# A change to a kernel

A Trainium2 kernel in raw Bass. Each change is traced through the code before it is run; then its result is given, and at the end why.

## The inputs

From the reference program:

~~~python
kernel_name = 'mk_perceiver_d2_seqx_r4_09e98b'
~~~

The reference program's inputs, by name, type and shape:

~~~text
x: float32 [8, 64, 256]
ctx_1024: float32 [8, 1024, 256]
fside_Bx16xSxS2_0: float32 [8, 16, 64, 1024]
L0_xattn_Wq: float32 [256, 256]
L0_xattn_Wk: float32 [256, 256]
L0_xattn_Wv: float32 [256, 256]
L0_xattn_Wo: float32 [256, 256]
L0_xattn_W1: float32 [1024, 256]
L0_xattn_b1: float32 [1024]
L0_xattn_W2: float32 [256, 1024]
L0_xattn_b2: float32 [256]
L0_xattn_g1: float32 [256]
L0_xattn_be1: float32 [256]
L0_xattn_g2: float32 [256]
L0_xattn_be2: float32 [256]
L0_attn_Ww: float32 [256, 256]
L0_attn_Wr: float32 [256, 256]
L0_attn_decay: float32 [4]
L0_attn_log_alpha: float32 [4]
L0_ffn_Wg: float32 [8, 256, 1024]
L0_ffn_Wu: float32 [8, 256, 1024]
L0_ffn_Wd: float32 [8, 1024, 256]
L1_xattn_Wq: float32 [256, 1024]
L1_xattn_Wkv: float32 [256, 2048]
L1_xattn_Wout: float32 [1024, 256]
L1_xattn_bout: float32 [256]
L1_attn_W_qkv: float32 [768, 256]
L1_attn_W_proj: float32 [256, 256]
L1_attn_b_proj: float32 [256]
L1_attn_ln_gamma: float32 [256]
L1_attn_ln_beta: float32 [256]
L1_attn_spatial_centers: float32 [256, 2]
L1_ffn_Wr: float32 [8, 256]
L1_ffn_br: float32 [8]
L1_ffn_W1: float32 [8, 1024, 256]
L1_ffn_b1: float32 [8, 1024]
L1_ffn_W2: float32 [8, 256, 1024]
L1_ffn_b2: float32 [8, 256]
~~~

## The kernel

This version passes the check below. Parts that the changes do not touch are left out, as marked.

~~~python
import numpy as np
import concourse.bass as bass
from concourse import mybir
from concourse.alu_op_type import AluOpType as ALU
F32 = mybir.dt.float32
F32R = mybir.dt.float32r
ACT = mybir.ActivationFunctionType
AX = mybir.AxisListType
P = 128
B, S, D = 8, 64, 256
TOK = B * S
NT = TOK // P
KC = D // P
KEYS = 1024
KT = KEYS // P
H, DK = 16, 16
FF, FC = 1024, 8
# ... lines 18 to 20 left out
MH, MD = 4, 64
# ... lines 22 to 27 left out
def const_layout():
# ... lines 29 to 57 left out
    at, where, cols = 0, {}, []
# ... lines 59 to 67 left out
TILES = [("T", 6, 1), ("T", 6, 0), ("K", 2), ("K", 3), ("T", 7, 1), ("T", 7, 0), ("T", 0, 1), ("T", 0, 0),
# ... lines 69 to 78 left out
class Chain:
    def __init__(self, eng, sem):
        self.eng, self.sem, self.base, self.n = eng, sem, 0, 0
    def add(self, ins):
# ... lines 83 to 86 left out
    def step(self, ins):
        self.add(ins)
        self.sync()
    def enter(self, i, per):
        self.before, self.per = self.base + self.n, per
# ... lines 92 to 95 left out
def perceiver(nc, A, out):
    sems = {}
    def sem(name):
        if name not in sems:
            sems[name] = nc.alloc_semaphore(name)
        return sems[name]
# ... lines 102 to 104 left out
    x_tok = sb("x_tok", NT, D)
    xn_tok = sb("xn_tok", NT, D)
    y_tok = sb("y_tok", NT, D)
    tmp_tok = sb("tmp_tok", NT, D)
    xnT = sb("xnT", KC, TOK)
    aT = sb("aT", KC, TOK)
# ... lines 111 to 118 left out
    PS = nc.alloc_psum_tensor("PS", [P, 8, 512], F32)
    def C(name):
        a, b = CONST_AT[name]
        return consts[:, a:b]
    class Carve:
        def __init__(self, at=0):
# ... lines 125 to 143 left out
    def bank(n, k=1):
        return PS[:, n:n + k, :].rearrange("p a b -> p (a b)")
    def bcast(ap, axis, shape):
        return ap.unsqueeze(axis).to_broadcast([ap.shape[0], *shape])
# ... lines 148 to 160 left out
    ca.at = after_w
# ... lines 162 to 180 left out
    MT, IT, T, TT, CT, X = (cb(MH, NT, P) for _ in range(6))
    vb, vnew = cb(NT, D), cb(NT, D)
    rkT, wkT = cb(KC, TOK), cb(KC, B, S)
    ssq, rinvB = cb(NT * MH), cb(NT * MH)
    cc = Carve(cb.at)
    CW = 6 * P
    stage = [cc(FC, CW) for _ in range(2)]
    cc = Carve(0)
    w_h, w_l = carve_r(cc, "w_h", 4, CW), carve_r(cc, "w_l", 4, CW)
    h_h, h_l = carve_r(cc, "h_h", 4, TOK), carve_r(cc, "h_l", 4, TOK)
    sg, hm = cc(2, TOK), cc(2, TOK)
    assert cc.at <= cb.at
    cd = Carve()
    U = cd(KC, XH, TOK)
    wv1, wo1 = cd(KC, FF), cd(FC, D)
    after_wo1 = cd.at
    wq1, wkT1 = cd(KC, FF), cd(FC, D)
    hT_flat = hT[:].rearrange("p a b -> p (a b)")
    ctxT1 = [cd(KC, KEYS), hT_flat[:, 0:KC * KEYS].rearrange("p (k n) -> p k n", k=KC)]
    ctxG = [cd(GRP, D), hT_flat[:, KC * KEYS:].rearrange("p (g n) -> p g n", g=GRP)]
    Ub = cd(KC, GRP, P)
    after_ub = cd.at
    Ub0 = [Ub[:, 0], tmp_tok[:].rearrange("p a b -> p (a b)").rearrange("p (g n) -> p g n", g=GRP)]
    Z, PTx = cd(2, 4, P), cd(2, 4, P)
# ... lines 205 to 220 stand in the diff
    wf1 = [wblk[:, j, 0:KC * FF].rearrange("p (k n) -> p k n", k=KC) for j in range(3)]
    wf2 = [wblk[:, j, KC * FF:KC * FF + FC * D].rearrange("p (k n) -> p k n", k=FC) for j in range(3)]
    bf1 = [wblk[:, j, KC * FF + FC * D:] for j in range(3)]
    wrt, b2f = cf(KC, NEXP), cf(D)
    logit, eq8, oh8 = cf(NT, NEXP), cf(NT, NEXP), cf(NT, NEXP)
    top = cf(NT)
    ohT8 = cf(TOK)
    over, blocks8 = cf(NEXP, NT), cf(NEXP)
    ends3, ends, starts3, starts = cf(NEXP, NEXP), cf(NEXP), cf(NEXP, NEXP), cf(NEXP)
    ended, owner, owner_row = cf(NB, NEXP), cf(NB), cf(NB)
# ... lines 231 to 233 left out
    placeT = cf(TOK)
    xg = cf(KC, P)
    hb = cf(FC, P)
    xn_h, xn_l = carve_r(cf, "xn_h", NT, D), carve_r(cf, "xn_l", NT, D)
    pick = carve_r(cf, "pick", 3, NT, P)
    pickT = carve_r(cf, "pickT", 3, TOK)
    yb_h, yb_l = carve_r(cf, "yb_h", D), carve_r(cf, "yb_l", D)
    rows = nc.alloc_sbuf_tensor_at("rows", [P, NB], mybir.dt.int32, offset=arena_base + 4 * cf.at)
    cf(NB)
    def ln_stats(dve, ch, src, tiles):
        for t in tiles:
            ch.add(dve.bn_stats(stats[:, t, :], src[:, t, :]))
    def ln_dve(dve, ch, k, src, dst, signal=None):
# ... lines 247 to 262 left out
    def tr_pe(pe, k, src, b0=0):
        for t in range(NT):
            pe.wait_ge(sem("tr_src"), NT * (k - 1) + t + 1)
            for kc in range(KC):
                last = pe.transpose(PS[:, b0 + kc, t * P:(t + 1) * P],
                                    src[:, t, kc * P:(kc + 1) * P], C("ident"))
                if t == NT - 1:
                    last.then_inc(sem("tr_ps"), 1)
    def tr_dve(dve, k, dst, b0=0, affine=None):
        dve.wait_ge(sem("tr_ps"), 2 * k - 1)
        if affine:
            dve.tensor_scalar(dst[:, 0], bank(b0), cols[:, 0:1], cols[:, 2:3], ALU.mult,
                              ALU.add).then_inc(sem("tr_sb"), 1)
        else:
            dve.tensor_copy(dst[:, 0], bank(b0)).then_inc(sem("tr_sb"), 1)
    def tr_act(act, k, dst, b0=0, affine=None):
        act.wait_ge(sem("tr_ps"), 2 * k)
        if affine:
            act.activation(dst[:, 1], bank(b0 + 1), ACT.Identity, scale=cols[:, 1:2],
                           bias=cols[:, 3:4]).then_inc(sem("tr_sb"), 1)
        else:
            act.copy(dst[:, 1], bank(b0 + 1)).then_inc(sem("tr_sb"), 1)
    def split_act(act, k, b0=0):
        act.wait_ge(sem("tr_ps"), 2 * k)
        for kc in range(KC):
            act.copy(xnT_h[:, kc], bank(b0 + kc)).then_inc(sem("tr_h"), 1)
    def split_dve(dve, n, b0=0):
        for kc in range(KC):
            dve.wait_ge(sem("tr_h"), 2 * n + kc - 1)
# ... lines 292 to 297 left out
    def tok_mm(pe, lhsT, rhs, b0, s, n=D):
        kk = lhsT.shape[1]
        for t in range(NT):
            for k in range(kk):
                last = pe.matmul(PS[:, b0 + t // 2, (t % 2) * D:(t % 2) * D + n],
                                 lhsT[:, k, t * P:(t + 1) * P], rhs[:, k, 0:n],
                                 start=k == 0, stop=k == kk - 1)
            if t % 2:
                last.then_inc(s, 1)
    def two(ap, i):
        return ap[:, 2 * i:2 * i + 2, :].rearrange("p a b -> p (a b)")
# ... lines 309 to 314 left out
    with nc.Block() as block:
        @block.sync
        def _(sp):
            sp.dma_start(x_tok[:], A["x"].rearrange("(t p) d -> p t d", p=P)).then_inc(sem("in_x"), 16)
            sp.dma_start(consts[:], A["consts"]).then_inc(sem("in_const"), 16)
            def w_in(dst, src, s):
                sp.dma_start(dst, src.rearrange("(k p) n -> p k n", p=P)).then_inc(sem(s), 16)
# ... lines 322 to 324 left out
            def context_in(b, first=False):
                if not first:
                    sp.wait_ge(sem("a_cl"), b * 2)
# ... lines 328 to 330 left out
            def bias_in(b, u, first=False):
                if not first:
                    sp.wait_ge(sem("a_tps0"), b * 8 + u - 7)
# ... lines 334 to 349 left out
            sp.wait_ge(sem("a_wkv"), 1)
            w_in(wo0, A["wo0"], "in_wo0")
            sp.wait_ge(sem("a_ot"), 2 * B + 1)
# ... lines 353 to 356 left out
            sp.wait_ge(sem("a2_o"), 2)
            with sp.Fori(0, NEXP // 2) as i:
                for e2 in range(2):
                    sp.wait_ge(sem("c_wl"), i * 16 + 8 * e2 + 8)
                    settle(sp)
                    sp.dma_start(stage[e2], A["wall"][bass.ds(i * 2 + e2, 1)].rearrange("a p c n -> p (a c) n"))\
                      .then_inc(sem(f"c_w{e2}"), 16)
            sp.wait_ge(sem("c_dn"), 4 + 8 * NEXP)
            w_in(wq1, A["wq1"], "in_wq1")
            w_in(wkT1, A["wkT1"], "in_wk1")
            w_in(wv1, A["wv1"], "in_wvo1")
            w_in(wo1, A["wo1"], "in_wvo1")
            with sp.Fori(0, B // 2) as i:
                for j in range(2):
                    b = i * 2 + j
                    sp.wait_ge(sem("d_sim"), b * 2 + 1)
                    settle(sp)
                    sp.dma_start(ctxT1[j], A["ctxT"][bass.ds(b, 1)].rearrange("a (k p) n -> p (a k) n", p=P))\
                      .then_inc(sem(f"d_ctxT{j}"), 16)
                    sp.wait_ge(sem("d_w"), b * 4 + 1)
# ... lines 377 to 383 stand in the diff
            w_in(wrt, A["wrt"], "in_wrt")
            sp.dma_start(b2f[0:NEXP], A["b2f"]).then_inc(sem("in_wrt"), 16)
            sp.wait_ge(sem("x_tok"), 6)
            sp.dma_start(out.rearrange("(t p) d -> p t d", p=P), x_tok[:]).then_inc(sem("stored"), 16)
            sp.wait_ge(sem("stored"), 16)
        @block.gpsimd
        def _(pool):
            def context(b, i, first=False):
                pool.wait_ge(sem("a_ctx_in"), b * 16 + 16)
                if not first:
                    pool.wait_ge(sem("a_vps"), b * 4 - 4)
                    settle(pool)
                for ki in range(KC):
                    pool.tensor_copy(ctx_h[i][:, ki], ctxT0[:, ki]).then_inc(sem("a_ch"), 1)
                context_low(b, i)
            def context_low(b, i):
                for ki in range(KC):
                    pool.wait_ge(sem("a_ch"), b * 2 + ki + 1)
                    pool.tensor_tensor(ctx_l[i][:, ki], ctxT0[:, ki], wide(ctx_h[i][:, ki]), ALU.subtract)\
                        .then_inc(sem("a_cl"), 1)
            def queries(b, i):
                for part, z in ((q_h, qz_h), (q_l, qz_l)):
                    pool.tensor_tensor(z[i][:], bcast(wide(part[:, :, bass.ds(b * S, S)]), 2, (KC, 2, S)),
                                       bcast(bcast(C("half2"), 1, (KC, 2)), 3, (KC, 2, S)), ALU.mult)\
# ... lines 408 to 422 left out
            pool.wait_ge(sem("d_ue0"), 2 * FC)
            def grouped(i, j):
                b = i * 2 + j
                pool.wait_ge(sem("d_sim"), b * 2 + 1)
                settle(pool)
                pool.tensor_copy(Ub0[j].rearrange("p g (h i) -> p g h i", i=GI),
                                 U[:, 0, :, bass.ds(b * S, S)].rearrange("p h (g i) -> p g h i", i=GI))\
                    .then_inc(sem("d_ub0"), 1)
            pool.wait_ge(sem("d_ub0"), 1)
            grouped(0, 1)
            with pool.Fori(1, B // 2) as i:
# ... lines 434 to 441 stand in the diff
                        pool.wait_ge(sem("e_y"), 1)
                    else:
                        pool.wait_ge(sem("e_yown"), 4 * i + n)
                    pool.tensor_tensor(pair(y_tok, i), pair(y_tok, i), vec(v), ALU.mult if n == 0 else ALU.add)\
                        .then_inc(sem("e_yown"), 1)
                pool.wait_ge(sem("e_yown"), 4 * i + 3)
                pool.tensor_tensor(pair(x_tok, i), pair(x_tok, i), pair(y_tok, i), ALU.add)\
                    .then_inc(sem("e_yown"), 1)
            pool.wait_ge(sem("f_rows"), 1)
            for k in range(NB):
                if k >= 3:
                    pool.wait_ge(sem("f_dn"), k - 2)
                pool.indirect_dma_start(wblk[:, k % 3, :], None, A["wf"],
                                        bass.IndirectOffsetOnAxis(ap=rows[:, k:k + 1], axis=0))\
                    .then_inc(sem(f"f_w{k % 3}"), 16)
        @block.tensor
        def _(pe):
# ... lines 459 to 463 left out
            tr_pe(pe, 1, xn_tok)
            pe.wait_ge(sem("in_wq0"), 16)
            pe.wait_ge(sem("tr_sb"), 2)
# ... lines 467 to 471 left out
            def tile_free(b, *tile, first=False, last_batch=False, tail=False):
                at, early = TILES.index(tile), False
                while True:
                    at -= 3
                    if at < 0:
                        if early:
                            return
                        at, early = at + len(TILES), True
# ... lines 480 to 510 left out
            def scores(b, i, p):
                if p % 2 == 0:
                    pe.wait_ge(sem("a_kl"), b * 4 + p + 2)
                if p == 0:
                    pe.wait_ge(sem("a_qz"), b * 2 + 2)
                pe.wait_ge(sem("a_z"), b * 8 + 2 * p + 2)
                kc = p // 2
                for half in range(2):
                    c = slice(half * 512, (half + 1) * 512)
                    for n, (q, k) in enumerate(((qz_h, kT_h), (qz_h, kT_l), (qz_l, kT_h))):
                        for j2 in range(2):
                            j = 2 * (p % 2) + j2
                            r = slice(32 * j, 32 * j + 32)
                            last = pe.matmul(bank(2 * j2 + half), q[i][r, kc].rearrange("p a b -> p (a b)"),
                                             k[r, kc, c], start=n == 0, stop=n == 2)
                            if half and n == 2:
                                last.then_inc(sem("a_s"), 1)
# ... lines 528 to 536 left out
            def weighted(b, kc):
                if kc == 0:
                    pe.wait_ge(sem("a_vev"), b * 4 + 4)
                for g in range(2):
                    pe.wait_ge(sem(f"a_tev{g}"), b * 8 + 4 * kc + 4)
                pe.wait_ge(sem("a_ot"), b * 2 + kc + 1)
                for kt in range(KT):
                    for j in range(4):
                        pe.matmul(PS[32 * j:32 * j + 32, 7, 0:P],
                                  v0[:, kt, kc * P + 32 * j:kc * P + 32 * j + 32],
                                  pT[:, j, kt, :], start=kt == 0, stop=kt == KT - 1)
                pe.wait_ge(sem("a_rl"), b * 2 + kc + 1)
                for j in range(4):
                    last = pe.matmul(PS[32 * j:32 * j + 32, 7, P:P + S], rdiag[:, j, :], C("pick64"),
                                     start=True, stop=True)
                last.then_inc(sem("a_pv"), 1)
# ... lines 553 to 605 left out
            tok_mm(pe, aT, wo0, 0, sem("a2_o"))
            tr_pe(pe, 2, tmp_tok, 4)
            pe.wait_ge(sem("in_w12"), 32)
            pe.wait_ge(sem("tr_sb"), 4)
# ... lines 610 to 617 left out
            tok_mm(pe, hT, w2_0, 4, sem("a2_y"))
            tr_pe(pe, 3, xn_tok)
            pe.wait_ge(sem("in_wwr"), 32)
            pe.wait_ge(sem("tr_sb"), 6)
            tok_mm(pe, xnT, ww, 2, sem("b_v"))
            tr_pe(pe, 4, tmp_tok, 4)
            pe.wait_ge(sem("tr_sb"), 8)
# ... lines 625 to 671 left out
            pe.wait_ge(sem("tr_sb"), 10)
            tok_mm(pe, aT, wr, 2, sem("b_out"))
            tr_pe(pe, 6, xn_tok)
            pe.wait_ge(sem("tr_l"), 2)
            def down(i, s, start=False, stop=False):
                pe.wait_ge(sem("c_hl"), i * 16 + s + 1)
                for t in range(NT):
                    tk = slice(t * P, (t + 1) * P)
# ... lines 680 to 702 left out
            pe.wait_ge(sem("tr_sb"), 12)
# ... lines 704 to 713 left out
            for c in range(FC):
# ... lines 715 to 717 left out
                for dc in range(KC):
                    for h2 in range(2):
                        if c:
                            pe.wait_ge(sem(f"d_ue{dc}"), 2 * (c - 1) + h2 + 1)
                        r = slice(64 * h2, 64 * h2 + 64)
                        pe.matmul(bank(2 + 2 * h2 + dc), wkT1[r, c, dc * P:(dc + 1) * P], qs1[r, c % 2, :],
                                  start=True, stop=True).then_inc(sem(f"d_u{dc}"), 1)
# ... lines 725 to 738 left out
            def sums(i, j):
# ... lines 740 to 746 left out
                for hf in range(2):
                    pe.wait_ge(sem("d_te"), b * 2 + hf + 1)
                    for dc in range(KC):
                        pe.wait_ge(sem(f"d_we{dc}"), b * 2 + hf + 1)
# ... lines 751 to 767 left out
            for c in range(FC):
                if c >= 2:
                    pe.wait_ge(sem("d_oe"), c - 1)
                for ki in range(KC):
                    for h2 in range(2):
                        last = pe.matmul(PS[64 * h2:64 * h2 + 64, c % 2, :],
                                         wv1[:, ki, (2 * c + h2) * XD:(2 * c + h2 + 1) * XD],
                                         U[:, ki, 2 * c + h2, :], start=ki == 0, stop=ki == KC - 1)
                last.then_inc(sem("d_o"), 1)
            pe.wait_ge(sem("d_oe"), FC)
            tok_mm(pe, hT, wo1, 2, sem("d_out"))
# ... lines 779 to 826 stand in the diff
                    last = pe.matmul(PS[:, 2, t * NEXP:(t + 1) * NEXP], xnT[:, ki, t * P:(t + 1) * P],
                                     wrt[:, ki, :], start=ki == 0, stop=ki == KC - 1)
            last.then_inc(sem("f_log"), 1)
            pe.wait_ge(sem("f_oh8"), 1)
            counts = lambda a, b: PS[:, 4, a * NEXP:b * NEXP]
            chose = lambda a, b: oh8[:, a:b, :].rearrange("p t e -> p (t e)")
            pe.matmul(counts(0, NT + 1), zero8, C("column")[:, 0:(NT + 1) * NEXP], start=True, stop=False)
            pe.matmul(counts(0, NT), C("earlier"), chose(0, NT), start=False, stop=False)
            for back in range(1, NT + 1):
                last = pe.matmul(counts(back, NT + 1), C("ones"), chose(0, NT + 1 - back), start=False,
                                 stop=back == NT)
            last.then_inc(sem("f_count"), 1)
            for t in range(NT):
                last = pe.transpose(PS[0:NEXP, 3, t * P:(t + 1) * P], oh8[:, t, :], C("ident"))
            last.then_inc(sem("f_oht"), 1)
            def gather(k, j):
                pe.wait_ge(sem("f_pick"), k + 1)
                for kc in range(KC):
                    for t in range(NT):
                        for part in (xn_h, xn_l):
                            last = pe.matmul(PS[:, 0, kc * P:(kc + 1) * P], part[:, t, kc * P:(kc + 1) * P],
# ... lines 848 to 859 left out
            def step(i, j, first=False, last_step=False):
                k = i * 3 + j
                pe.wait_ge(sem(f"f_w{j}"), i * 16 + 16)
                pe.wait_ge(sem("f_xg"), k + 1)
                for c in range(FC):
                    for ki in range(KC):
                        last = pe.matmul(PS[:, 1 + c // 4, (c % 4) * P:(c % 4 + 1) * P],
                                         wf1[j][:, ki, c * P:(c + 1) * P], xg[:, ki, :],
                                         start=ki == 0, stop=ki == KC - 1)
                    if c % 4 == 3:
                        last.then_inc(sem("f_upd" if c // 4 else "f_upa"), 1)
                if not first:
                    scatter(k - 1, (j + 2) % 3)
                if not last_step:
                    gather(k + 1, (j + 1) % 3)
                for c in range(FC):
                    pe.wait_ge(sem("f_hd" if c // 4 else "f_ha"), k * 4 + c % 4 + 1)
                    last = pe.matmul(PS[:, 5, 0:D], hb[:, c, :], wf2[j][:, c, :], start=c == 0, stop=c == FC - 1)
                last.then_inc(sem("f_dn"), 1)
# ... lines 879 to 897 left out
        def _(act):
            act.sem_inc(sem("d_we1"), 2)
            ln_act(act, 1)
            def context(ki):
                act.wait_ge(sem("a_ctx_in"), 16)
                act.copy(ctx_h[0][:, ki], ctxT0[:, ki]).then_inc(sem("a_ch"), 1)
            tr_act(act, 1, xnT)
            act.wait_ge(sem("in_wkv0"), 32)
            act.copy(wk_h[:], wk0).then_inc(sem("a_wkvh"), 1)
            act.copy(wv_h[:], wv0).then_inc(sem("a_wkvh"), 1)
            context(0)
            context(1)
            for mo in range(KC):
                act.wait_ge(sem("a_qps"), mo + 1)
                act.mul(qT0[:, mo], bank(2 + mo), DK ** -0.5).then_inc(sem("a_qsb"), 1)
            for mo in range(KC):
                act.wait_ge(sem("a_qsb"), mo + 1)
                act.copy(q_h[:, mo], qT0[:, mo]).then_inc(sem("a_qh"), 1)
# ... lines 916 to 923 left out
            def exps(b, u):
                act.wait_ge(sem("a_z"), b * 8 + u + 3)
                act.activation(ring[:, u, :], ring[:, u, :], ACT.Exp, bias=nmax0[:, u:u + 1], scale=-1.0,
                               accum_out=rsum0[:, u:u + 1]).then_inc(sem("a_exp"), 1)
# ... lines 928 to 975 left out
            act.activation(ed, dec, ACT.Exp, scale=-1.0).then_inc(sem("b_functions"), 1)
            act.wait_ge(sem("b_arguments"), 1)
            act.activation(lg, small[:, 56:60], ACT.Ln).then_inc(sem("b_functions"), 1)
            act.activation(alpha, lal, ACT.Exp).then_inc(sem("b_functions"), 1)
# ... lines 980 to 994 left out
            for i in range(2):
                act.wait_ge(sem("b_v"), i + 1)
                act.copy(two(vb, i), bank(2 + i)).then_inc(sem("b_copied"), 1)
            act.wait_ge(sem("tr_ps"), 8)
            act.copy(rkT[:, 1], bank(5))
            act.copy(wkT[:, 1, :, 1:S], bank(5).rearrange("p (b s) -> p b s", b=B)[:, :, 0:S - 1])\
               .then_inc(sem("tr_sb"), 1)
            for h in range(MH):
                act.wait_ge(sem("b_gram"), h + 1)
                act.copy(IT[:, h].rearrange("p a b -> p (a b)"), bank(4 + h)).then_inc(sem("b_copied"), 1)
            for k in range(1, LEVELS):
                for h in range(MH):
                    act.wait_ge(sem("b_x"), 4 * (k - 1) + h + 1)
                    act.copy(X[:, h].rearrange("p a b -> p (a b)"), bank(h)).then_inc(sem("b_xsb"), 1)
            for i in range(2):
                act.wait_ge(sem("b_vn"), i + 1)
                act.copy(two(vnew, i), bank(4 + i)).then_inc(sem("b_vnsb"), 1)
            tr_act(act, 5, aT)
            ln_act(act, 5)
            def weights(i, s):
# ... lines 1015 to 1017 left out
                act.copy(w_h[:, s % 4, :], stage[s // 8 % 2][:, s % 8, :]).then_inc(sem("c_wh"), 1)
            def experts(i, last_two=False):
                for s in range(16):
# ... lines 1021 to 1026 left out
                    act.copy(h_h[:, s % 4, :], hm[:, s % 2, :]).then_inc(sem("c_hh"), 1)
# ... lines 1028 to 1035 left out
            def queries(c):
# ... lines 1037 to 1040 left out
                act.mul(qs1[:, c % 2, :], bank(c % 2), XD ** -0.5).then_inc(sem("d_qs"), 1)
            queries(0)
            for c in range(FC):
                if c + 1 < FC:
                    queries(c + 1)
                for h2 in range(2):
                    act.wait_ge(sem("d_u1"), 2 * c + h2 + 1)
                    act.copy(U[:, 1, 2 * c + h2, :], bank(3 + 2 * h2)).then_inc(sem("d_ue1"), 1)
            act.wait_ge(sem("d_ue0"), 2 * FC)
            act.copy(Ub0[0].rearrange("p g (h i) -> p g h i", i=GI),
                     U[:, 0, :, 0:S].rearrange("p h (g i) -> p g h i", i=GI)).then_inc(sem("d_ub0"), 1)
            def exps(b):
                for hf in range(2):
                    act.wait_ge(sem("d_z"), b * 2 + hf + 3)
                    for g in range(4):
                        last = act.activation(Z[:, hf, g, :], Z[:, hf, g, :], ACT.Exp, bias=mx1[:, hf, g:g + 1],
                                              scale=-1.0, accum_out=rs1[:, hf, g:g + 1])
                    last.then_inc(sem("d_e"), 1)
            def transposed(b):
                for hf in range(2):
                    act.wait_ge(sem("d_t"), b * 2 + hf + 3)
                    act.copy(PTx[:, hf].rearrange("p a b -> p (a b)"), bank(2 + hf)).then_inc(sem("d_te"), 1)
            def summed(b):
                for hf in range(2):
                    act.wait_ge(sem("d_w"), b * 4 + hf * 2 + 7)
                    act.copy(U[:, 1, :, bass.ds(b * S + hf * 32, 32)].rearrange("p h (g i) -> p g h i", g=4),
                             PS[:, 5 + 2 * hf, :].rearrange("p (g h i) -> p g h i", g=4, h=XH))\
                       .then_inc(sem("d_we1"), 1)
            exps(0)
            with act.Fori(1, B) as b:
                transposed(b - 1)
                exps(b)
                summed(b - 1)
            transposed(B - 1)
            summed(B - 1)
            for c in range(FC):
                act.wait_ge(sem("d_o"), c + 1)
                act.copy(hT[:, c, :], bank(c % 2)).then_inc(sem("d_oe"), 1)
# ... lines 1079 to 1116 stand in the diff
            act.copy(ohT8[0:NEXP], PS[0:NEXP, 3, :]).then_inc(sem("f_ohs"), 1)
            def tokens(k):
                act.wait_ge(sem("f_x"), k + 1)
                act.copy(xg.rearrange("p a b -> p (a b)"), PS[:, 0, 0:KC * P]).then_inc(sem("f_xg"), 1)
            def result(k):
                act.wait_ge(sem("f_dn"), k + 1)
                act.copy(yb_h[:], PS[:, 5, 0:D]).then_inc(sem("f_yh"), 1)
            def step(i, j, first=False, last_step=False):
                k = i * 3 + j
                if not first:
                    result(k - 1)
                act.wait_ge(sem(f"f_w{j}"), i * 16 + 16)
                act.wait_ge(sem("f_upa"), k + 1)
                for c in range(4):
                    act.activation(hb[:, c, :], PS[:, 1, c * P:(c + 1) * P], ACT.Relu, bias=bf1[j][:, c:c + 1])\
                       .then_inc(sem("f_ha"), 1)
                if not last_step:
                    tokens(k + 1)
            tokens(0)
            act.wait_ge(sem("f_place"), 1)
            act.copy(placeT, bank(4)).then_inc(sem("f_placeT"), 1)
# ... lines 1138 to 1147 left out
        def _(dve):
            ch = Chain(dve, sem("dve_own"))
# ... lines 1150 to 1159 left out
            ln_dve(dve, ch, 1, x_tok, xn_tok, sem("tr_src"))
            tr_dve(dve, 1, xnT)
            def key(b, n):
                c = slice((n % 2) * 512, (n % 2 + 1) * 512)
                dve.wait_ge(sem("a_kh"), b * 4 + n + 1)
                dve.tensor_tensor(kT_l[:, n // 2, c], bank(tile_bank("K", n)), wide(kT_h[:, n // 2, c]),
                                  ALU.subtract).then_inc(sem("a_kl"), 1)
# ... lines 1167 to 1171 left out
            def inverse(b, kc):
                dve.wait_ge(sem("a_exp"), b * 8 + 4 * kc + 4)
                ch.step(dve.reciprocal(rinv0, rsum0[:, 4 * kc:4 * kc + 4]))
                dve.tensor_tensor(rdiag, bcast(rinv0, 2, (4, 32)), bcast(C("pair32"), 1, (4, 32)),
                                  ALU.mult).then_inc(sem("a_rl"), 1)
            def outputs(b, kc):
                dve.wait_ge(sem("a_pv"), b * 2 + kc + 1)
                ch.step(dve.tensor_scalar(osel, PS[:, 7, 0:S], C("half2")[:, 0:1], None, ALU.mult))
                ch.step(dve.scalar_tensor_tensor(osel2, PS[:, 7, S:2 * S], C("half2")[:, 1:2], osel,
                                                 ALU.mult, ALU.add))
                dve.tensor_tensor(aT[:, kc, bass.ds(b * S, S)], osel2, PS[:, 7, P:P + S], ALU.mult)\
                   .then_inc(sem("a_ot"), 1)
            def scores(b, u, settled):
                dve.wait_ge(sem("a_s"), b * 8 + u + 1)
                dve.wait_ge(sem(f"a_bias_in{u}"), b * 16 + 16)
                if not settled:
                    settle(dve)
                dve.tensor_tensor_reduce(out=ring[:, u, :], in0=bank(2 * (u % 2), 2), in1=ring[:, u, :],
                                         scale=-1.0, scalar=3e38, op0=ALU.add, op1=ALU.min,
                                         accum_out=nmax0[:, u:u + 1]).then_inc(sem("a_z"), 1)
# ... lines 1192 to 1227 left out
            dve.tensor_tensor(wk_l[:], wk0, wide(wk_h[:]), ALU.subtract).then_inc(sem("a_wkv"), 1)
            dve.tensor_tensor(wv_l[:], wv0, wide(wv_h[:]), ALU.subtract).then_inc(sem("a_wkv"), 1)
            for mo in range(KC):
                dve.wait_ge(sem("a_qh"), mo + 1)
# ... lines 1232 to 1255 left out
            ln_dve(dve, ch, 2, y_tok, tmp_tok, sem("tr_src"))
# ... lines 1257 to 1284 left out
            dve.sem_inc(sem("x_tok"), 1)
            ln_stats(dve, ch, x_tok, range(NT))
            ln_dve(dve, ch, 4, x_tok, xn_tok, sem("tr_src"))
            tr_dve(dve, 3, xnT)
            heads = lambda ap: ap[:].rearrange("p t (h d) -> p (t h) d", h=MH)
            dve.wait_ge(sem("tr_src"), 3 * NT)
            ch.step(dve.tensor_tensor(tmp_tok[:], xn_tok[:], xn_tok[:], ALU.mult))
            dve.reduce_sum(ssq, heads(tmp_tok), axis=AX.X).then_inc(sem("b_arguments"), 1)
# ... lines 1293 to 1295 left out
            dve.tensor_tensor(heads(tmp_tok), heads(xn_tok), bcast(rinvB, 2, (NT * MH, MD)), ALU.mult)\
               .then_inc(sem("tr_src"), NT)
            dve.wait_ge(sem("tr_ps"), 7)
            ch.add(dve.tensor_copy(rkT[:, 0], bank(4)))
            dve.tensor_copy(wkT[:, 0, :, 1:S], bank(4).rearrange("p (b s) -> p b s", b=B)[:, :, 0:S - 1])\
               .then_inc(sem("tr_sb"), 1)
            tiles = lambda ap: bcast(ap, 1, (NT, P))
            for h in range(MH):
# ... lines 1304 to 1307 left out
                ch.add(dve.tensor_tensor(T[:, h], tiles(C("ident")), T[:, h], ALU.subtract))
                ch.step(dve.tensor_tensor(TT[:, h], MT[:, h], tiles(C("up0")), ALU.mult))
                ch.add(dve.tensor_tensor(TT[:, h], tiles(C("ident")), TT[:, h], ALU.subtract))
                dve.tensor_tensor(CT[:, h], MT[:, h], tiles(C("up1")), ALU.mult).then_inc(sem("b_ct"), 1)
            for k in range(1, LEVELS):
                for h in range(MH):
# ... lines 1314 to 1316 left out
                    if k == LEVELS - 1:
                        dve.tensor_tensor(TT[:, h], TT[:, h], new_tt, ALU.subtract).then_inc(sem("b_inv"), 1)
# ... lines 1319 to 1323 left out
            for h in range(MH):
                dve.wait_ge(sem("b_copied"), 3 + h)
                dve.tensor_tensor(IT[:, h], IT[:, h], tiles(decayed[:, h, :]), ALU.mult).then_inc(sem("b_inv"), 1)
            dve.wait_ge(sem("b_functions"), 3)
            for i in range(2):
                dve.wait_ge(sem("b_o"), i + 1)
                dve.tensor_tensor(pair(tmp_tok, i).rearrange("p t (h d) -> p t h d", h=MH),
                                  PS[:, 6 + i, :].rearrange("p (t h d) -> p t h d", t=2, h=MH),
                                  bcast(bcast(small[:, 52:56], 1, (2, MH)), 3, (2, MH, MD)), ALU.mult)\
                   .then_inc(sem("tr_src"), 2)
# ... lines 1334 to 1340 left out
            dve.sem_inc(sem("x_tok"), 1)
            ln_dve(dve, ch, 5, x_tok, xn_tok, sem("tr_src"))
            def weights(i, s):
                dve.wait_ge(sem("c_wh"), i * 16 + s + 1)
                dve.tensor_tensor(w_l[:, s % 4, :], stage[s // 8 % 2][:, s % 8, :], wide(w_h[:, s % 4, :]),
                                  ALU.subtract).then_inc(sem("c_wl"), 1)
# ... lines 1347 to 1367 left out
            dve.sem_inc(sem("x_tok"), 1)
            ln_stats(dve, ch, x_tok, range(NT))
            ln_dve(dve, ch, 6, x_tok, xn_tok, sem("tr_src"))
            tr_dve(dve, 7, xnT)
            for c in range(FC):
                for h2 in range(2):
                    dve.wait_ge(sem("d_u0"), 2 * c + h2 + 1)
                    dve.tensor_copy(U[:, 0, 2 * c + h2, :], bank(2 + 2 * h2)).then_inc(sem("d_ue0"), 1)
# ... lines 1376 to 1380 left out
            def scores(b):
                for hf in range(2):
                    dve.wait_ge(sem("d_sim"), b * 2 + hf + 4)
                    dve.wait_ge(sem("d_t"), b * 2 + hf + 1)
                    settle(dve)
                    for g in range(4):
                        last = dve.tensor_tensor_reduce(out=Z[:, hf, g, :], in0=PS[:, hf, g * P:(g + 1) * P],
                                                        in1=C("group"), scale=-1.0, scalar=3e38, op0=ALU.add,
                                                        op1=ALU.min, accum_out=mx1[:, hf, g:g + 1])
                    last.then_inc(sem("d_z"), 1)
# ... lines 1391 to 1403 left out
            dve.wait_ge(sem("d_ue1"), 2 * FC)
            grouped(0)
            scores(0)
            grouped(1)
            probabilities(0)
            with dve.Fori(1, B - 1) as b:
                ch.enter(b - 1, 2)
                scores(b)
# ... lines 1412 to 1415 left out
            scores(B - 1)
            probabilities(B - 1)
            summed(B - 2)
            summed(B - 1)
            ch.step(dve.tensor_tensor(pair(x_tok, 0), pair(x_tok, 0), vec(V_BOUT), ALU.add))
            ch.step(dve.tensor_tensor(pair(x_tok, 1), pair(x_tok, 1), vec(V_BOUT), ALU.add))
            for i in range(2):
                dve.wait_ge(sem("d_out"), i + 1)
                ch.step(dve.tensor_tensor(two(x_tok, i), bank(2 + i), two(x_tok, i), ALU.add))
                ln_stats(dve, ch, x_tok, (2 * i, 2 * i + 1))
            ch.sync()
            dve.sem_inc(sem("x_tok"), 1)
            ln_dve(dve, ch, 7, x_tok, xn_tok, sem("tr_src"))
# ... lines 1429 to 1482 stand in the diff
                                      ALU.add))
            ch.step(dve.reduce_max(top, logit, axis=AX.X))
            ch.step(dve.tensor_tensor(eq8, logit, bcast(top, 2, (NT, NEXP)), ALU.is_equal))
            ch.step(dve.tensor_tensor(eq8, eq8, bcast(C("first"), 1, (NT, NEXP)), ALU.mult))
            ch.step(dve.reduce_max(top, eq8, axis=AX.X))
            dve.tensor_tensor(oh8, eq8, bcast(top, 2, (NT, NEXP)), ALU.is_equal).then_inc(sem("f_oh8"), 1)
            dve.wait_ge(sem("f_xnh"), 1)
            dve.tensor_tensor(xn_l[:], xn_tok[:], wide(xn_h[:]), ALU.subtract).then_inc(sem("f_xnl"), 1)
            dve.wait_ge(sem("f_count"), 1)
            ch.step(dve.tensor_tensor(over, bcast(PS[:, 4, NT * NEXP:(NT + 1) * NEXP], 2, (NEXP, NT)),
                                      bcast(C("full"), 1, (NEXP, NT)), ALU.is_gt))
            ch.step(dve.reduce_sum(blocks8, over, axis=AX.X))
            square = lambda ap: ap.rearrange("p (a b) -> p a b", a=NEXP)
            ch.add(dve.tensor_tensor(ends3, bcast(blocks8, 1, (NEXP, NEXP)), square(C("upto")), ALU.mult))
            ch.step(dve.tensor_tensor(starts3, bcast(blocks8, 1, (NEXP, NEXP)), square(C("before")), ALU.mult))
            ch.add(dve.reduce_sum(ends, ends3, axis=AX.X))
            ch.step(dve.reduce_sum(starts, starts3, axis=AX.X))
            ch.step(dve.tensor_tensor(ended, bcast(ends, 1, (NB, NEXP)), bcast(C("block"), 2, (NB, NEXP)), ALU.is_le))
            ch.step(dve.reduce_sum(owner, ended, axis=AX.X))
            ch.step(dve.tensor_scalar(owner, owner, float(NEXP - 1), float(P), ALU.min, ALU.mult))
            ch.step(dve.tensor_scalar(owner_row, owner, C("row")[:, 0:1], None, ALU.add))
            dve.tensor_copy(rows[:], owner_row).then_inc(sem("f_rows"), 1)
            ch.step(dve.tensor_tensor(place3, PS[:, 4, 0:NT * NEXP].rearrange("p (t e) -> p t e", t=NT),
                                      bcast(starts, 1, (NT, NEXP)), ALU.add))
# ... lines 1507 to 1517 left out
            def result(k):
                dve.wait_ge(sem("f_yh"), k + 1)
                dve.tensor_tensor(yb_l[:], PS[:, 5, 0:D], wide(yb_h[:]), ALU.subtract).then_inc(sem("f_yl"), 1)
            def step(i, j, first=False, last_steps=False):
                k = i * 3 + j
                if not first:
                    result(k - 1)
                dve.wait_ge(sem(f"f_w{j}"), i * 16 + 16)
                dve.wait_ge(sem("f_upd"), k + 1)
                for c in range(4):
                    dve.tensor_scalar(hb[:, 4 + c, :], PS[:, 2, c * P:(c + 1) * P], bf1[j][:, 4 + c:5 + c], 0.0,
                                      ALU.add, ALU.max).then_inc(sem("f_hd"), 1)
                if not last_steps:
                    picks(k + 2, (j + 2) % 3)
                picksT(k, j)
            picks(0, 0)
            dve.tensor_tensor(placed, bcast(C("ident"), 1, (NT, P)), bcast(place, 2, (NT, P)), ALU.mult)\
# ... lines 1535 to 1550 left out
            dve.sem_inc(sem("x_tok"), 1)
# ... lines 1552 to 1595 left out
~~~

## The check

Each version is built for the chip and then run in the instruction-level simulator with its race detector on. The run must end, and the outputs must be finite and agree with the reference within bounds. A version can fail by a data race, a semaphore race, a deadlock, NaN or inf, wrong values, a read of memory that it has not written, or a refusal by the build. The simulator fills memory that was never written with NaN and refuses most reads of bytes that still belong to an earlier tile.

## Change 1, to the kernel above

~~~diff
--- before.py
+++ after.py
@@ -205,16 +205,16 @@
     qs1 = cd(2, TOK)
     mx1, rs1, ri1 = cd(2, 4), cd(2, 4), cd(2, 4)
     ce = Carve()
-    wqkv, wproj = ce(KC, 3 * D), ce(KC, D)
     qTe = ce(KC, TOK)
-    kTz = ce(KC, 8, TOK)
+    kz = ce(KC, 2, TOK)
     Ze = ce(NT, H, S)
-    PzT = ce(2, H, P)
-    mxe, rie = ce(NT, H), ce(NT, H)
+    PT = ce(NT, H // 2, P)
+    mxe, rie = ce(NT, H), ce(KC, TOK)
     assert ce.at <= after_wo1
     ce = Carve(after_wo1)
-    Pz = ce(NT, H, P)
-    ve = ce(NT, H, DK + 1)
+    wqkv, wproj = ce(KC, 3 * D), ce(KC, D)
+    ce.at = after_wo1 + 2 * KC * FF
+    vpair = ce(B, H // 2, 2, DK)
     assert ce.at <= after_ub
     cf = Carve()
     wblk = cf(3, ROW1)
@@ -377,7 +377,8 @@
                     settle(sp)
                     sp.dma_start(ctxG[j], A["ctxG"][bass.ds(b, 1)].rearrange("a p g n -> p (a g) n"))\
                       .then_inc(sem(f"d_ctxG{j}"), 16)
-            sp.wait_ge(sem("x_tok"), 4)
+            for dc in range(KC):
+                sp.wait_ge(sem(f"d_u{dc}"), 2 * FC)
             w_in(wqkv, A["wqkv"], "in_wqkv")
             w_in(wproj, A["wproj"], "in_wproj")
             sp.wait_ge(sem("x_tok"), 5)
@@ -434,8 +435,7 @@
                 grouped(i, 0)
                 grouped(i, 1)
             pool.wait_ge(sem("d_w"), 4 * B + 5)
-            pool.memset(Pz, 0.0)
-            pool.memset(ve, 1.0).then_inc(sem("e_set"), 1)
+            pool.memset(vpair, 0.0).then_inc(sem("e_set"), 1)
             for i in range(2):
                 for n, v in enumerate((V_LNG, V_LNB, V_BPROJ)):
                     if n == 0:
@@ -779,48 +779,88 @@
             tr_pe(pe, 8, xn_tok)
             pe.wait_ge(sem("tr_sb"), 14)
             pe.wait_ge(sem("in_wqkv"), 16)
-            for mo in range(4):
+            for kc in range(KC):
+                for qk in range(2):
+                    for ki in range(KC):
+                        w = slice(qk * D + kc * P, qk * D + (kc + 1) * P)
+                        last = pe.matmul(bank(4 + 2 * kc + qk), wqkv[:, ki, w], xnT[:, ki],
+                                         start=ki == 0, stop=ki == KC - 1)
+                    last.then_inc(sem("e_qk"), 1)
+            wv_pairs = wqkv[:, :, 2 * D:3 * D].rearrange("p k (g h d) -> p k g h d", h=2, d=DK)
+            for b in range(B):
                 for ki in range(KC):
-                    last = pe.matmul(bank(2 + mo), wqkv[:, ki, mo * P:(mo + 1) * P], xnT[:, ki],
-                                     start=ki == 0, stop=ki == KC - 1)
-                last.then_inc(sem("e_qk"), 1)
-            tok_mm(pe, xnT, wqkv[:, :, 2 * D:3 * D], 6, sem("e_v"))
-            pe.wait_ge(sem("e_qsb"), 4)
-            pe.wait_ge(sem("e_ksb"), 2)
-            for t in range(NT):
+                    for h2 in range(2):
+                        last = pe.matmul(PS[64 * h2:64 * h2 + 64, b // 4, (b % 4) * P:(b % 4 + 1) * P],
+                                         xnT[:, ki, b * S:(b + 1) * S], wv_pairs[:, ki, :, h2, :],
+                                         start=ki == 0, stop=ki == KC - 1)
+                if b % 4 == 3:
+                    last.then_inc(sem("e_v"), 1)
+            def scores(t):
                 for kc in range(KC):
                     for b2 in range(2):
                         tk = slice((2 * t + b2) * S, (2 * t + b2 + 1) * S)
-                        last = pe.matmul(PS[64 * b2:64 * b2 + 64, 2 * t + kc, :], qTe[:, kc, tk],
-                                         kTz[:, kc, :, tk], start=True, stop=True)
-                    last.then_inc(sem("e_s"), 1)
+                        for j in range(4):
+                            r, c = slice(32 * j, 32 * j + 32), (t % 2) * D + kc * P
+                            last = pe.matmul(PS[64 * b2:64 * b2 + 64, 4 * (1 - t // 2) + j, c:c + P],
+                                             qTe[r, kc, tk], kz[r, kc, :, tk], start=True, stop=True)
+                last.then_inc(sem("e_s"), 1)
+            pe.wait_ge(sem("e_qsb"), 2)
+            pe.wait_ge(sem("e_ksb"), 2)
+            scores(0)
+            scores(1)
+            pe.wait_ge(sem("e_vsb"), 4)
+            scores(2)
+            scores(3)
             def turned(t):
-                pe.wait_ge(sem("e_e"), 2 * t + 2)
-                for g in range(4):
-                    if t == 0:
-                        pe.wait_ge(sem("e_z"), g + 1)
-                    else:
-                        pe.wait_ge(sem(f"e_te{g % 2}"), 2 * t + g // 2 - 1)
-                    for hh in range(4):
-                        last = pe.transpose(PS[:, g, hh * P:(hh + 1) * P], Pz[:, t, 4 * g + hh, :], C("ident"))
+                pe.wait_ge(sem("e_e"), t + 1)
+                if t < 2:
+                    pe.wait_ge(sem("e_z"), 2)
+                for g in range(2):
+                    if t >= 2:
+                        pe.wait_ge(sem("e_te"), 2 * (t - 2) + g + 1)
+                    for n in range(4):
+                        last = pe.transpose(PS[:, 4 + 2 * (t % 2) + g, n * P:(n + 1) * P],
+                                            Ze[:, t, 8 * g + 2 * n:8 * g + 2 * n + 2, :].rearrange("p a b -> p (a b)"),
+                                            C("ident"))
                     last.then_inc(sem("e_t"), 1)
+            def weighted(t):
+                def at(kc):
+                    return kc * D + (t % 2) * P
+                for kc in range(KC):
+                    for j in range(4):
+                        pe.matmul(PS[32 * j:32 * j + 32, 2 * (t // 2) + 1, at(kc):at(kc) + P], C("pair32"),
+                                  PT[:, t, 2 * j + kc, :], start=True, stop=True)
+                for kc in range(KC):
+                    for b2 in range(2):
+                        b = 2 * t + b2
+                        for j in range(4):
+                            last = pe.matmul(PS[32 * j:32 * j + 32, 2 * (t // 2), at(kc) + b2 * S:at(kc) + (b2 + 1) * S],
+                                             vpair[:, b, 4 * kc + j].rearrange("p h d -> p (h d)"),
+                                             PT[:, t, 2 * j + kc, b2 * S:(b2 + 1) * S], start=True, stop=True)
+                last.then_inc(sem("e_o"), 1)
             turned(0)
+            turned(1)
+            turned(2)
+            pe.wait_ge(sem("e_z"), 4)
             for t in range(NT):
-                if t + 1 < NT:
-                    turned(t + 1)
-                pe.wait_ge(sem("e_te0"), 2 * t + 2)
-                pe.wait_ge(sem("e_te1"), 2 * t + 2)
-                pe.wait_ge(sem("e_z"), 5 + t)
-                for h in range(H):
-                    last = pe.matmul(PS[:, 4 + t, h * (DK + 1):(h + 1) * (DK + 1)],
-                                     PzT[:, t % 2, h, :], ve[:, t, h, :], start=True, stop=True)
-                last.then_inc(sem("e_o"), 1)
-            tr_pe(pe, 9, tmp_tok, 0)
+                if t == 2:
+                    turned(3)
+                if t < 3:
+                    pe.wait_ge(sem("e_te"), 2 * t + 2)
+                else:
+                    pe.wait_ge(sem("e_te3"), 2)
+                weighted(t)
+            pe.wait_ge(sem("in_wproj"), 16)
+            for t in range(NT):
+                if t % 2 == 0:
+                    pe.wait_ge(sem("e_a"), t // 2 + 1)
+                for k in range(KC):
+                    last = pe.matmul(PS[:, 4 + t // 2, (t % 2) * D:(t % 2 + 1) * D], aT[:, k, t * P:(t + 1) * P],
+                                     wproj[:, k], start=k == 0, stop=k == KC - 1)
+                if t % 2:
+                    last.then_inc(sem("e_out"), 1)
+            tr_pe(pe, 9, xn_tok)
             pe.wait_ge(sem("tr_sb"), 16)
-            pe.wait_ge(sem("in_wproj"), 16)
-            tok_mm(pe, aT, wproj, 2, sem("e_out"))
-            tr_pe(pe, 10, xn_tok)
-            pe.wait_ge(sem("tr_sb"), 18)
             pe.wait_ge(sem("in_wrt"), 32)
             for t in range(NT):
                 for ki in range(KC):
@@ -1079,38 +1119,40 @@
             ln_act(act, 7)
             tr_act(act, 8, xnT)
             ln_act(act, 8)
-            for mo in range(KC):
-                act.wait_ge(sem("e_qk"), mo + 1)
-                act.mul(qTe[:, mo, :], bank(2 + mo), DK ** -0.5).then_inc(sem("e_qsb"), 1)
+            half2 = C("half2")
+            act.wait_ge(sem("e_qk"), 1)
+            act.mul(qTe[:, 0], bank(4), DK ** -0.5).then_inc(sem("e_qsb"), 1)
+            act.wait_ge(sem("e_qk"), 3)
+            act.mul(qTe[:, 1], bank(6), DK ** -0.5).then_inc(sem("e_qsb"), 1)
             act.wait_ge(sem("e_qk"), 4)
-            for h in range(8):
-                last = act.activation(kTz[:, 1, h, :], bank(5), ACT.Copy, scale=C("head8")[:, h:h + 1])
+            for h2 in range(2):
+                last = act.activation(kz[:, 1, h2, :], bank(7), ACT.Copy, scale=half2[:, h2:h2 + 1])
             last.then_inc(sem("e_ksb"), 1)
-            def exps(n):
-                act.wait_ge(sem("e_z"), n + 1)
-                hs = slice(8 * (n % 2), 8 * (n % 2) + 8)
-                for b2 in range(2):
-                    r = slice(64 * b2, 64 * b2 + 64)
-                    last = act.activation(Pz[r, n // 2, hs, 64 * b2:64 * b2 + 64], Ze[r, n // 2, hs, :], ACT.Exp)
-                last.then_inc(sem("e_e"), 1)
+            act.wait_ge(sem("e_set"), 1)
+            for n in range(2):
+                act.wait_ge(sem("e_v"), n + 1)
+                act.copy(vpair[0:S, 4 * n:4 * n + 4, :, 0, :],
+                         PS[0:S, n, :].rearrange("p (b g d) -> p b g d", b=4, d=DK)).then_inc(sem("e_vsb"), 1)
+            def exps(t):
+                act.wait_ge(sem("e_z"), t + 1)
+                z = Ze[:, t].rearrange("p a b -> p (a b)")
+                act.activation(z, z, ACT.Exp).then_inc(sem("e_e"), 1)
             def turned(t):
-                for g in (0, 2):
-                    act.wait_ge(sem("e_t"), 4 * t + g + 1)
-                    act.copy(PzT[:, t % 2, 4 * g:4 * g + 4, :].rearrange("p a b -> p (a b)"), bank(g))\
-                       .then_inc(sem("e_te0"), 1)
-            for n in range(4):
-                exps(n)
+                for g in range(2):
+                    act.wait_ge(sem("e_t"), 2 * t + g + 1)
+                    act.copy(PT[:, t, 4 * g:4 * g + 4, :].rearrange("p a b -> p (a b)"),
+                             bank(4 + 2 * (t % 2) + g)).then_inc(sem("e_te"), 1)
+            exps(0)
+            exps(1)
             turned(0)
-            for n in range(4, 6):
-                exps(n)
+            exps(2)
             turned(1)
-            for n in range(6, 8):
-                exps(n)
+            exps(3)
             turned(2)
-            turned(3)
-            tr_act(act, 9, aT)
+            act.wait_ge(sem("e_t"), 7)
+            act.copy(PT[:, 3, 0:4, :].rearrange("p a b -> p (a b)"), bank(6)).then_inc(sem("e_te3"), 1)
             ln_act(act, 9)
-            tr_act(act, 10, xnT)
+            tr_act(act, 9, xnT)
             act.copy(xn_h[:].rearrange("p a b -> p (a b)"), xn_tok[:].rearrange("p a b -> p (a b)"))\
                .then_inc(sem("f_xnh"), 1)
             act.wait_ge(sem("f_oht"), 1)
@@ -1429,54 +1471,43 @@
             tr_dve(dve, 8, xnT)
             ln_stats(dve, ch, xn_tok, range(NT))
             ln_dve(dve, ch, 8, xn_tok, y_tok).then_inc(sem("e_y"), 1)
-            dve.wait_ge(sem("e_qk"), 3)
-            dve.tensor_tensor(kTz[:, 0], bcast(bank(4), 1, (8, TOK)), bcast(C("head8"), 2, (8, TOK)),
+            dve.wait_ge(sem("e_qk"), 2)
+            dve.tensor_tensor(kz[:, 0], bcast(bank(5), 1, (2, TOK)), bcast(C("half2"), 2, (2, TOK)),
                               ALU.mult).then_inc(sem("e_ksb"), 1)
             dve.wait_ge(sem("e_set"), 1)
-            for i in range(2):
-                dve.wait_ge(sem("e_v"), i + 1)
-                dve.tensor_copy(ve[:, 2 * i:2 * i + 2, :, 0:DK],
-                                bank(6 + i).rearrange("p (t h d) -> p t h d", t=2, h=H)).then_inc(sem("e_qsb"), 1)
-            def scores(n):
-                t, hs = n // 2, slice(8 * (n % 2), 8 * (n % 2) + 8)
-                s3 = PS[:, n, :].rearrange("p (h k) -> p h k", h=8)
-                dve.wait_ge(sem("e_s"), n + 1)
-                ch.step(dve.reduce_max(mxe[:, t, hs], s3, axis=AX.X))
-                dve.tensor_tensor(Ze[:, t, hs, :], s3, bcast(mxe[:, t, hs], 2, (8, S)), ALU.subtract)\
-                   .then_inc(sem("e_z"), 1)
-            def turned(t):
-                for g in (1, 3):
-                    dve.wait_ge(sem("e_t"), 4 * t + g + 1)
-                    dve.tensor_copy(PzT[:, t % 2, 4 * g:4 * g + 4, :].rearrange("p a b -> p (a b)"), bank(g))\
-                       .then_inc(sem("e_te1"), 1)
-            def output(t):
-                dve.wait_ge(sem("e_o"), t + 1)
-                o = PS[:, 4 + t, 0:H * (DK + 1)].rearrange("p (h d) -> p h d", h=H)
-                ch.step(dve.reciprocal(rie[:, t, :], o[:, :, DK]))
-                dve.tensor_tensor(tmp_tok[:, t, :].rearrange("p (h d) -> p h d", h=H), o[:, :, 0:DK],
-                                  bcast(rie[:, t, :], 2, (H, DK)), ALU.mult).then_inc(sem("tr_src"), 1)
-            for n in range(6):
-                scores(n)
-            turned(0)
-            scores(6)
-            scores(7)
-            turned(1)
-            turned(2)
+            for n in range(2):
+                dve.wait_ge(sem("e_v"), n + 1)
+                dve.tensor_copy(vpair[S:P, 4 * n:4 * n + 4, :, 1, :],
+                                PS[S:P, n, :].rearrange("p (b g d) -> p b g d", b=4, d=DK)).then_inc(sem("e_vsb"), 1)
+            def scores(t):
+                s4 = PS[:, 4 * (1 - t // 2):4 * (1 - t // 2) + 4, (t % 2) * D:(t % 2 + 1) * D]\
+                    .rearrange("p j (c k) -> p j c k", k=S)
+                m4 = mxe[:, t].rearrange("p (j c) -> p j c", j=4)
+                dve.wait_ge(sem("e_s"), 2 * (t // 2) + 2)
+                ch.step(dve.reduce_max(m4, s4, axis=AX.X))
+                dve.tensor_tensor(Ze[:, t].rearrange("p (j c) k -> p j c k", j=4), s4, bcast(m4, 3, (4, 4, S)),
+                                  ALU.subtract).then_inc(sem("e_z"), 1)
+            def output(n):
+                tk = slice(n * D, (n + 1) * D)
+                dve.wait_ge(sem("e_o"), 2 * n + 2)
+                num, total = (PS[:, 2 * n + i, :].rearrange("p (k c) -> p k c", k=KC) for i in range(2))
+                ch.step(dve.reciprocal(rie[:, :, tk], total))
+                dve.tensor_tensor(aT[:, :, tk], num, rie[:, :, tk], ALU.mult).then_inc(sem("e_a"), 1)
+            for t in range(NT):
+                scores(t)
             output(0)
-            turned(3)
+            dve.wait_ge(sem("e_t"), 8)
+            dve.tensor_copy(PT[:, 3, 4:8, :].rearrange("p a b -> p (a b)"), bank(7)).then_inc(sem("e_te3"), 1)
             output(1)
-            output(2)
-            output(3)
-            tr_dve(dve, 9, aT)
             dve.wait_ge(sem("e_yown"), 8)
             for i in range(2):
                 dve.wait_ge(sem("e_out"), i + 1)
-                ch.step(dve.tensor_tensor(two(x_tok, i), bank(2 + i), two(x_tok, i), ALU.add))
+                ch.step(dve.tensor_tensor(two(x_tok, i), bank(4 + i), two(x_tok, i), ALU.add))
                 ln_stats(dve, ch, x_tok, (2 * i, 2 * i + 1))
             ch.sync()
             dve.sem_inc(sem("x_tok"), 1)
             ln_dve(dve, ch, 9, x_tok, xn_tok, sem("tr_src"))
-            tr_dve(dve, 10, xnT)
+            tr_dve(dve, 9, xnT)
             dve.wait_ge(sem("f_log"), 1)
             router_b = bcast(vecs[:, V_RBR, 0:NEXP], 1, (NT, NEXP))
             ch.step(dve.tensor_tensor(logit, PS[:, 2, 0:NT * NEXP].rearrange("p (t e) -> p t e", t=NT), router_b,
~~~

### Trace

1. Hunks in order.
 - Carving: `wqkv`/`wproj` move to `after_wo1`. `vpair` sits at `after_wo1 + 2*KC*FF`. `kz`, `PT` and a larger `rie` replace `kTz`, `PzT`, `Pz` and `ve`.
 - SP: the `x_tok >= 4` wait becomes `d_u0`, `d_u1 >= 16`.
 - Pool: one memset, of `vpair`.
 - PE: q/k in banks 4-7, V in banks 0-1, row-tiled scores, `turned`, `weighted`, projection in banks 4-5, one transpose fewer.
 - ACT: q scaling, `kz[:,1]`, half of `vpair`, exps in place, `PT` copies.
 - DVE: `kz[:,0]`, the other half of `vpair`, scores over four banks, `output` straight to `aT`, `tr_dve` 9.

2. Space. `wq1` is 2048 columns at `after_wo1`, and `wqkv` 1536 + `wproj` 512 fill it exactly. `vpair` starts 4096 columns on, past `wkT1`, and its 8*8*2*16 = 2048 columns cover exactly `ctxT1[0]`. The first carve is 1024 + 2048 + 4096 + 4096 + 64 + 1024 = 12352 columns. U alone has 2*16*512 = 16384, so both asserts hold.

3. May the early `wqkv` DMA overwrite `wq1` while PE reads it? The readers are the query matmuls feeding `qs1`, which precede the last `d_u` matmuls. Each `d_u{dc}` receives 2*FC = 16 increments, and the Trainium skill's TensorE page says matmuls start and complete in program order. The value 16 on both is the final one. `wkT1` is not overwritten. Closed for the printed readers.

4. `vpair` memset: Pool waits `d_w >= 4*B+5` = 37. ACT's last wait in `summed(7)` is 28+2+7 = 37, so this is the final sum. PE has by then read every `ctxT1[0]`. ACT and DVE both wait `e_set >= 1` before writing. Closed.

5. Do U's old contents have readers when `qTe`, `kz`, `Ze` and `PT` are written? U's last readers are the `d_o` matmuls. All new writers follow `e_qk` or later PE signals, behind those matmuls. Later, `wrt` starts at 3*4104 = 12312, so it overlaps the tail of `rie` (11328 to 12352). Its DMA waits `x_tok >= 5`, which DVE raises after `output(1)` and `ch.sync()`. `wblk` waits `f_rows`, later still. `pickT`, `yb_h` and `rows` may meet `wqkv` and are written only in the router and expert phase. Closed.

6. q/k banks: kc 0 gives q in bank 4 (`e_qk` 1) and k in bank 5 (2); kc 1 gives q in bank 6 (3) and k in bank 7 (4). ACT takes 4, 6, 7 at 1, 3, 4; DVE takes 5 at 2. `e_qsb >= 2` and `e_ksb >= 2` precede scores, so all four banks are drained.

7. V: output rows 64*h2, bank b//4, columns (b%4)*128. The two h2 groups interleave over ki, each with `start` at ki 0. Does one clear the other's written bits? They use quadrants 0-1 and 2-3, and the PSUM page makes the zero region bank by quadrant. A later b clears bits only of finished groups. `wv_pairs[:, ki, :, h2, :]` has 8*16 = 128 columns. Banks 0-1 were drained at `tr_sb >= 14`. Closed.

8. The V copies have ACT reading bank n on partitions 0-63 and DVE the same bank on 64-127, possibly together. The PSUM page states that different quadrants of one bank run clean. A checker working by whole bank would object; no printed line shows such a checker. The destination halves are disjoint.

9. Scores: t = 0,1 use banks 4+j and t = 2,3 use banks j, columns (t%2)*256 + kc*128. Row tile j always goes to its own bank, so two row tiles never share one. Before t = 2, `e_vsb >= 4` needs two ACT and two DVE increments, which frees banks 0-1. Banks 2-3 held `d_out`, read by DVE before the `tr_src` values that PE has seen. The 32-row by 64-column operands start at multiples of 32; the TensorE page requires start partitions of 0/32/64/96.

10. DVE reads four banks after `e_s >= 2*(t//2)+2`: 2, 2, 4, 4. Both tokens tiles of those banks are then written, and PE is on the other four. Shapes: `s4` is [128,4,4,64] and `m4` is [128,4,4]. `ch.step` separates the maximum from its reader. Head slot is 4j + 2kc + h2. `kz` masks the 16-row half by `half2`, which `outputs` uses as (p%32)//16.

11. `turned`: bank 4+2*(t%2)+g. For t = 0,1 it waits `e_z >= 2`, so scores 0 and 1 have both been read. For t = 2 it waits `e_te` 1, 2; for t = 3, `e_te` 3, 4; these are exactly the copies of the same banks. Block 4g+n of `PT` is head pair 2j+kc, with partition h2*64+key and column the query.

12. `weighted`: `vpair[:, b, 4*kc+j]` holds keys of head h in partition half h and columns h*16..; outside is zero. The product lands in feature 128kc+32j+16h+d. For totals, does `pair32` sum the right half? In `inverse` and the `rdiag`/`pick64` matmul it has to be 1 where p//64 == m//16, or the passing normalisation would select the wrong head. So the total matches the numerator's row. Banks 0-3 are free after `e_z >= 4`. Columns kc*256+(t%2)*128 match `(k c)` in `output`.

13. Does any cycle form? PE reaches `turned(2)`, needing `e_e` 3. ACT gets there after `turned(0)`, which needs `e_t` 2, already given; `exps(2)` needs `e_z` 3, and DVE's four scores depend only on `e_s`. PE then needs `e_te` 2 and 4, and `turned(3)` needs `e_e` 4, which ACT raises before its `turned(2)`. DVE's `output(0)` needs `e_o` 2, then `e_t` 8 from `turned(3)`. `weighted(3)` waits `e_te3 >= 2`, one from each engine, and `output(1)` follows at `e_o` 4. No cycle.

14. `output(0)` reads banks 0-1 after `e_o` 2 while PE goes on to banks 2-3. `reciprocal` is stepped before its reader, and the multiply has only one PSUM input. Projection writes banks 4 and 5; ACT drained those at `e_te` 6, waited before `weighted(2)`. `e_a` 1 and 2 gate aT halves of 256 tokens. DVE reads `bank(4 + i)`.

15. Counts after removing a transpose: `tr_pe` 9 waits `tr_src` 33..36, which `ln_dve` 9 now supplies because `output` no longer increments it. `tr_ps` waits are 17 and 18. `tr_sb` goes from 14 to 16. Banks 0-1 for transpose 9 and 2, 3, 4 for the router were read by DVE before those signals; bank 5 likewise.

16. Weighing: no printed fault is met. The riskiest new access is `wqkv` landing in `wq1` during the cross-attention loop, closed by `sp.wait_ge(sem(f"d_u{dc}"), 2 * FC)`. Next are the split-bank V copies, closed by disjoint quadrants. Residual doubt is in builder limits on mixed tile sizes and in hidden lines. The forecast is a pass.

Verdict before the run: it passes the check (chance of passing: 86 in 100).

### Result

The version passed the check. It also gave the right result on a Trainium2 chip.

## Why change 1 passed

A near version failed with a data race:

~~~text
PsumBankConflict: PSUM bank conflict (core 0): DVE READ(PS) and the earlier PE WRITE(PS) both use PSUM bank 4, partitions 0-31, and nothing orders them: the earlier instruction is PE instruction #4509 and engine DVE is only synchronized with PE instructions through #4500.
Prior Instruction I-3817 :  PE Matmult out=[dt.float32@PS_set+2432:[[4096, 64], [1, 128]]] in=[dt.float32@arena_set+2176:[[36000, 32], [512, 2], [1, 64]], dt.float32@arena_set+640:[[36000, 32], [1, 64]]] start_tensor_calc=True stop_tensor_calc=True tile_size=(32, 64) tile_position=(0, 0) 
[cut]
~~~

From that version to this one:

~~~diff
--- before.py
+++ after.py
@@ -825,7 +825,9 @@
                     last.then_inc(sem("e_t"), 1)
             def weighted(t):
+                def at(kc):
+                    return kc * D + (t % 2) * P
                 for kc in range(KC):
                     for j in range(4):
-                        pe.matmul(PS[32 * j:32 * j + 32, 2 + kc, t * P:(t + 1) * P], C("pair32"),
+                        pe.matmul(PS[32 * j:32 * j + 32, 2 * (t // 2) + 1, at(kc):at(kc) + P], C("pair32"),
                                   PT[:, t, 2 * j + kc, :], start=True, stop=True)
                 for kc in range(KC):
@@ -833,5 +835,5 @@
                         b = 2 * t + b2
                         for j in range(4):
-                            last = pe.matmul(PS[32 * j:32 * j + 32, kc, b * S:(b + 1) * S],
+                            last = pe.matmul(PS[32 * j:32 * j + 32, 2 * (t // 2), at(kc) + b2 * S:at(kc) + (b2 + 1) * S],
                                              vpair[:, b, 4 * kc + j].rearrange("p h d -> p (h d)"),
                                              PT[:, t, 2 * j + kc, b2 * S:(b2 + 1) * S], start=True, stop=True)
@@ -1482,5 +1484,5 @@
                     .rearrange("p j (c k) -> p j c k", k=S)
                 m4 = mxe[:, t].rearrange("p (j c) -> p j c", j=4)
-                dve.wait_ge(sem("e_s"), t + 1)
+                dve.wait_ge(sem("e_s"), 2 * (t // 2) + 2)
                 ch.step(dve.reduce_max(m4, s4, axis=AX.X))
                 dve.tensor_tensor(Ze[:, t].rearrange("p (j c) k -> p j c k", j=4), s4, bcast(m4, 3, (4, 4, S)),
@@ -1489,6 +1491,7 @@
                 tk = slice(n * D, (n + 1) * D)
                 dve.wait_ge(sem("e_o"), 2 * n + 2)
-                ch.step(dve.reciprocal(rie[:, :, tk], PS[:, 2:4, tk]))
-                dve.tensor_tensor(aT[:, :, tk], PS[:, 0:2, tk], rie[:, :, tk], ALU.mult).then_inc(sem("e_a"), 1)
+                num, total = (PS[:, 2 * n + i, :].rearrange("p (k c) -> p k c", k=KC) for i in range(2))
+                ch.step(dve.reciprocal(rie[:, :, tk], total))
+                dve.tensor_tensor(aT[:, :, tk], num, rie[:, :, tk], ALU.mult).then_inc(sem("e_a"), 1)
             for t in range(NT):
                 scores(t)
~~~

`scores(0)` and `scores(1)` on PE write different columns of the same banks 4 to 7 with no wait between them. The PSUM page says that a TensorE write and a VectorE read in one bank and quadrant collide even at disjoint columns, so DVE may not read tile 0 while tile 1 is being written. The line that prevents this is `dve.wait_ge(sem("e_s"), 2 * (t // 2) + 2)`. It asks for 2, 2, 4, 4, so each group of four banks is finished before its first read.

The near version asked for `t + 1`, which is 1 for tile 0. The out offset 2432 in its message is bank 4 (2048) plus 384, and 384 = D + P: tile 1, kc 1, j 0. Each tile takes 16 matmuls. If #4500 is the last of `scores(0)`, then #4509 is the ninth of `scores(1)`, which is kc 1, b2 0, j 0, the same matmul. The DVE reader is not printed by name; it is likely the `reduce_max` of tile 0.

While DVE reads banks 4 to 7, PE goes on to banks 0 to 3. It comes back to 4 to 7 in `turned` only after `e_z` reaches 2. The outputs follow the same rule: `output(0)` reads banks 0 and 1 while `weighted(2)` writes banks 2 and 3.

The trace in hindsight. The forecast was right. Step 10 decided it: it recounts the wait as 2, 2, 4, 4 and states that both tiles of the banks are then written while PE is on the other four. Step 14 closes the same risk for the outputs.

Step 8 left open whether a checker might work by whole bank. The message names "bank 4, partitions 0-31", which fits a check by bank and quadrant, and both the simulator and the chip accepted the split copies. The build accepted the mixed tile sizes doubted in step 16. Step 12 inferred the contents of `pair32` from its use, and step 3 depended on query matmuls that the listing leaves out; the correct result on the chip supports the first.

To carry over. When one reader is widened over several PSUM banks that successive matmul groups fill column by column, check that its wait covers the last group writing any of those banks, not only the group whose columns it reads.
